# A change to a kernel

A Trainium2 kernel in raw Bass. Each change is traced through the code before it is run; then its result is given, and at the end why.

## The inputs

From the reference program:

~~~python
kernel_name = 'mk_conv_seq_d2_conv_nchw64_d6ac4a'
~~~

The reference program's inputs, by name, type and shape:

~~~text
x: float32 [8, 64, 256, 256]
L0_conv_gauss_kernel: float32 [9, 9]
L0_conv_w1: float32 [64, 32]
L0_conv_b1: float32 [32]
L0_conv_w2: float32 [32, 1]
L0_conv_b2: float32 [1]
L1_conv_Ws: float32 [9, 64]
L1_conv_bs: float32 [9]
L1_conv_W1: float32 [12, 64]
L1_conv_b1: float32 [12]
L1_conv_W2: float32 [576, 12]
L1_conv_b2: float32 [576]
L1_conv_std_ch: float32 [576]
L1_conv_Wc: float32 [64, 64, 3, 3]
L1_conv_bc: float32 [64]
~~~

## The kernel

This version passes the check below. Parts that the changes do not touch are left out, as marked.

~~~python
from contextlib import ExitStack
import numpy as np
import concourse.bass as bass
from concourse import mybir
ALU = mybir.AluOpType
ACT = mybir.ActivationFunctionType
F32 = mybir.dt.float32
BF16 = mybir.dt.bfloat16
AX_X = mybir.AxisListType.X
B, C, H, W = 8, 64, 256, 256
HID, MID = 32, 12
K0, R0 = 9, 4
ROWS = H // 2
BAND = 8
NBAND = ROWS // BAND
COLS = 64
NQ = W // COLS
# ... lines 18 to 20 left out
NV = 2 * NT * NQ
VA = 8
VP = 8
NP = (NV - VA) // VP
FR = 18
XW = W + 2 * R0
ER, EW = ROWS + 4, W + 2
BLK = 2 * NT + 1
TAPS = 9
NC1 = ROWS // 2 + 1
NO1 = ROWS // 2
NPIX = H * W
STD_SPATIAL = 1.4142135623730951 / 3
EPS1 = 1e-10
NPOOL = 5
NDVE = TAPS - NPOOL
FAR = -1.0e30
# ... lines 38 to 43 stand in the diff
    with ExitStack() as ctx:
        def sb(name, shape, dt=F32):
            return ctx.enter_context(nc.sbuf_tensor(name, shape, dt))
        def sem(name):
            return ctx.enter_context(nc.semaphore(name))
        E = sb("image", [128, ER, EW])
        g_neg = sb("g_neg", [128, 2, 64])
        g81_neg = sb("g81_neg", [128, K0 * K0])
# ... lines 52 to 59 left out
        b1_c, b2_c, bs_c, bconv_c, mb1_c = (cols[:, i:i + 1] for i in range(5))
# ... lines 61 to 69 left out
        xreg = sb("xreg", [128, XSLOTS * BAND * XW])
        work = sb("work", [128, 9600])
        def carve(region, start, n):
            assert start + n <= region.shape[1]
            return region[:, start:start + n], start + n
        xr = xreg[:, :].rearrange("p (r w) -> p r w", w=XW)
        at = 0
        xt_f, at = carve(work, at, 2 * BLK * 128)
        xt = xt_f.rearrange("p (n j s c) -> p n j s c", n=2, j=BLK, s=2)
        xb_f, at = carve(work, at, 3 * 384)
        xb = xb_f.rearrange("p (g j o) -> p g j o", g=3, j=3)
        h_f, at = carve(work, at, 512)
        h_sb = h_f[0:2 * HID, :]
        band_f, at = carve(work, at, NBUF * 1024)
        band = band_f.rearrange("p (n g k o) -> p n g k o", n=NBUF, g=NG, k=2)
        rs_sb, at = carve(work, at, 512)
        as_f, at = carve(work, at, 2 * 2 * 64)
        a_st = as_f[0:AROWS, :].bitcast(BF16).rearrange("p (n k o) -> p n k o", n=2, k=2)
        sp_f, at = carve(work, at, 96)
        a_parts = sp_f.bitcast(BF16).rearrange("p (k g v) -> p k g v", k=2, g=3)
        pix_f, at = carve(work, at, 6 * NV)
        ka, kb, a_pix, s_pix, r_pix, res_pix = (pix_f[:, NV * j:NV * j + NV] for j in range(6))
        taps_f, at = carve(work, at, 2 * VP * K0 * K0)
        taps = taps_f.rearrange("p (n v w) -> p n v w", n=2, v=VP)
        junk_f, at = carve(work, at, 2 * K0 * K0)
        junk = junk_f.rearrange("p (n w) -> p n w", n=2)
        graw_sb = work[:, 0:128]
        gin_sb = work[:, 128:256]
        gout_sb = work[:, 256:384]
# ... lines 99 to 106 stand in the diff
        sumb, at = carve(xreg, at, 512)
        tmp_f, at = carve(xreg, at, 1024)
        tmp = tmp_f.rearrange("p (n f) -> p n f", n=2)
        sf_f, at = carve(xreg, at, TAPS * 64)
        sel_sf_sb = sf_f[0:AROWS, :].bitcast(BF16).rearrange("p (t m) -> p t m", t=TAPS)
# ... lines 112 to 119 stand in the diff
        pair_sb = pair_f.rearrange("p (k m) -> p k m", k=2)
        mlp1_sb, at = carve(work, at, MID)
        mb2_sb, at = carve(work, at, TAPS)
        std_sb, at = carve(work, at, TAPS + 1)
        ss_f, at = carve(work, at, 2 * 256)
        sf_st = ss_f[0:AROWS, :].bitcast(BF16).rearrange("p (n f) -> p n f", n=2)
        fs_f, at = carve(work, at, 512)
        fs = fs_f[0:FR, :]
        lifted, at = carve(work, at, 512)
        fx_f, at = carve(work, at, 2 * 72)
        fx = fx_f.rearrange("p (n v t) -> p n v t", n=2, t=TAPS)
        fq_f, at = carve(work, at, 3 * 72)
        fq, fn, fres = (fq_f[:, 72 * j:72 * j + 72] for j in range(3))
        fsum, at = carve(work, at, 8)
        fsd_f, at = carve(work, at, 16)
        fsd = fsd_f.rearrange("p (n v) -> p n v", n=2)
        frec, at = carve(work, at, 8)
        fp_f, at = carve(work, at, 192)
        f_parts = fp_f.bitcast(BF16).rearrange("p (j g v) -> p j g v", j=4, g=3)
        banks = [ctx.enter_context(nc.psum_tensor(f"bank{i}", [128, 512], F32)) for i in range(8)]
# ... lines 140 to 143 left out
        f_ps, conv_ps, small_ps = banks[1], banks[5:7], banks[7]
        fx_ps = banks[2][:, 0:72]
        fst_ps = banks[2][:, 128:384].bitcast(BF16)[0:AROWS]
        const_in = sem("const_in")
        setup_dve = sem("setup_dve")
        setup_pool = sem("setup_pool")
        center_ready = sem("center_ready")
        x_in = [sem(f"x_in{i}") for i in range(XSLOTS)]
        ring_free = sem("ring_free")
        pads_done = sem("pads_done")
        pad16_done = sem("pad16_done")
        h_ready, h_done = sem("h_ready"), sem("h_done")
        ks_ready, k1_done, k2_done, ksq_done, a_ready = (
            sem(n) for n in ("ks_ready", "k1_done", "k2_done", "ksq_done", "a_ready"))
        taparg_done, tapexp_done, s_ready, s_act, r_ready = (
            sem(n) for n in ("taparg_done", "tapexp_done", "s_ready", "s_act", "r_ready"))
        hi_done, res_done, mid_done = ([sem(f"{n}{k}") for k in range(2)] for n in ("hi_done", "res_done", "mid_done"))
        parts_done, parts_turned, stack_done = (
            [sem(f"{n}{k}") for k in range(2)] for n in ("parts_done", "parts_turned", "stack_done"))
        abc_ready, arg_done, exp_done, bands_done = (
            sem(n) for n in ("abc_ready", "arg_done", "exp_done", "bands_done"))
        rs_ready, rs_done, blur_done, e_done = (
            sem(n) for n in ("rs_ready", "rs_done", "blur_done", "e_done"))
        xb_done, xt_ready, xt_done = sem("xb_done"), sem("xt_ready"), sem("xt_done")
        stats_done, mv_done, pair_ready, nd = (
            sem(n) for n in ("stats_done", "mv_done", "pair_ready", "norm_steps"))
        nvar_done, nsd_done, ncoef_done = sem("nvar_done"), sem("nsd_done"), sem("ncoef_done")
        norm_act, norm_dve, sums_dve = sem("norm_act"), sem("norm_dve"), sem("sums_dve")
        pooled_done, mlp1_ready, h12_done, mlp2_ready = (
            sem(n) for n in ("pooled_done", "mlp1_ready", "h12_done", "mlp2_ready"))
        cf_steps, css_done, csd_done = sem("cf_steps"), sem("css_done"), sem("csd_done")
        fpad_done = sem("fpad_done")
        halo_in, l1_const = sem("halo_in"), sem("l1_const")
        f_ready, fs_done, fx_ready, fx_done, fq_done, fsum_done, fsd_done = (
            sem(n) for n in ("f_ready", "fs_done", "fx_ready", "fx_done", "fq_done", "fsum_done", "fsd_done"))
        feps_done, frec_done, fnorm_done, f_hi, f_res, f_mid, f_parts_done, f_turned, f_split = (
            sem(n) for n in ("feps_done", "frec_done", "fnorm_done", "f_hi", "f_res", "f_mid",
# ... lines 181 to 188 stand in the diff
        block = ctx.enter_context(nc.Block())
        def x_loaded(b, i, kk):
            slot = kk % XSLOTS
            per_image = 32 * (5 if slot == 0 else 4)
            return x_in[slot], b * per_image + i * 32 + 32 * (kk // XSLOTS + 1)
        def pieces8(nn):
            first = BAND * nn + R0
            if nn < XSLOTS - 1:
# ... lines 197 to 200 left out
        def hold(eng, *waits):
            values = [(which, eng.to_reg(value)) for which, value in waits]
            eng.wait_ge(const_in, 16 * N_CONST)
            for which, value in values:
                eng.wait_ge(which, value)
        @block.sync
        def _(sp):
# ... lines 208 to 213 left out
            def load_group(b, i, kk):
# ... lines 215 to 218 left out
                for s in range(2):
                    lo, n, at = s * ROWS + BAND * k - R0, BAND, BAND * slot
                    if static and k == 0 and s == 0:
                        lo, n, at = 0, BAND - R0, at + R0
# ... lines 223 to 225 left out
                    sp.dma_start(xr[C * s:C * s + C, at:at + n, R0:R0 + W], src).then_inc(x_in[slot], 16)
            with sp.Fori(0, B) as b:
# ... lines 228 to 230 left out
                def refill(i, kk):
                    hold(sp, (e_done, b * (NBAND * NQ) + i * (4 * NQ) + (kk - 4 + 1) * NQ))
# ... lines 233 to 237 left out
                hold(sp, (e_done, (b + 1) * (NBAND * NQ)))
                for dst, src in ((pair_sb, pair), (wconv_sb, wconv), (mlp1_sb, mlp1), (mlp2_sb, mlp2), (mb2_sb, mb2),
                                 (std_sb[:, 0:TAPS], stdch), (sel_sf_sb.bitcast(mybir.dt.uint16), sel_sf)):
                    sp.dma_start(dst, src).then_inc(l1_const, 16)
                hold(sp, (norm_act, 5 * b + 5), (norm_dve, 3 * b + 3))
                sp.dma_start(E[0:C, ROWS + 2:ROWS + 4, 1:1 + W], E[C:2 * C, 2:4, 1:1 + W]).then_inc(halo_in, 16)
                sp.dma_start(E[C:2 * C, 0:2, 1:1 + W], E[0:C, ROWS:ROWS + 2, 1:1 + W]).then_inc(halo_in, 16)
                with sp.Fori(0, NO1 // 2) as i:
                    for j in range(2):
                        hold(sp, (out_done, b * NO1 + 2 * i + (1 + j)))
                        dst = out[bass.ds(b, 1)].rearrange("a c r w -> (a c) r w")
                        for s in range(2):
                            src = stage[C * s:C * s + C, j, :].rearrange("p (r w) -> p r w", w=W)
                            sp.dma_start(dst[:, bass.ds(i * 4 + (s * ROWS + 2 * j), 2), :], src)\
                              .then_inc(stored[j], 16)
                hold(sp, *((stored[j], (b + 1) * (32 * NO1 // 2)) for j in range(2)))
        @block.tensor
        def _(pe):
# ... lines 256 to 260 left out
            def hidden(b, i, nn, q):
# ... lines 262 to 265 left out
                for ring, row, n in parts:
                    src = xr[:, ring:ring + n, R0 + COLS * q:R0 + COLS * q + COLS]
                    mm = pe.matmul(dst[:, :, row:row + n, :], w1_sb[:, :],
                                   src.rearrange("p r (g c) -> p g r c", c=8), start=True, stop=True)
                mm.then_inc(h_ready, 1)
            def width(b, i, nn, q):
# ... lines 272 to 274 left out
                for t in range(NT):
                    v = 2 * (NT * q + t)
                    mm = pe.matmul(k_ps[:, v:v + 2], h_sb[:, 128 * t:128 * t + 128], w2_sb[:, :],
                                   start=True, stop=True)
                if q == NQ - 1:
                    mm.then_inc(ks_ready, 1)
# ... lines 281 to 286 left out
            def turn_blocks(b, i, nn, q, g):
                turn = 12 * nn + 3 * q + g
                if not (isinstance(i, int) and 48 * i + turn == 0):
                    pe.wait_ge(xt_done, b * 192 + i * 48 + turn)
                pe.wait_ge(xb_done, b * 192 + i * 48 + (nn * 12 + q * 3 + g + 1))
                for j in range(3):
                    mm = pe.transpose(xt_ps[:, 128 * j:128 * j + 128], xb[:, g, j, :], ident_sb[:, :])
                mm.then_inc(xt_ready, 1)
            def spread_a(b, i, nn, u, fresh=False):
# ... lines 296 to 300 left out
                for t in range(NT):
                    v = 2 * (NT * q + t) + s
                    mm = pe.matmul(abc_ps[u % 2][:, 128 * t:128 * t + 128],
                                   sel_a_sb[:, v:v + 1].to_broadcast([AROWS, 128]), a_st[:, nn % 2, 0, :],
                                   start=True, stop=True)
                mm.then_inc(abc_ready, 1)
            def spread_r(b, i, nn, q, first):
# ... lines 308 to 311 left out
                for t in range(NT):
                    for s in range(2):
                        v = 2 * (NT * q + t) + s
                        mm = pe.matmul(rs_ps[C * s:C * s + C, 128 * t:128 * t + 128],
                                       sel_a_sb[:, v:v + 1].to_broadcast([AROWS, C]), a_st[:, nn % 2, 1, :],
                                       start=True, stop=True)
                mm.then_inc(rs_ready, 1)
            def blur(b, i, nn, u, first, blocks):
# ... lines 320 to 327 left out
                for j in range(*blocks):
                    lo, hi = max(0, 128 * j - 64), min(128 * NG, 128 * j + 64)
                    out_lo, out_hi = max(0, 64 * (j - 1)), min(64 * NG, 64 * (j + 1))
                    mm = pe.matmul(low_ps[q % 2][C * s:C * s + C, out_lo:out_hi], xt[:, q % 2, j, s, :],
                                   moving[:, lo:hi], start=(j == 0), stop=(j == BLK - 1),
                                   skip_group_check=True)
                if blocks[1] == BLK:
                    mm.then_inc(bands_done, 1)
            def band_steps(b, i, nn, last):
                first = isinstance(i, int) and 4 * i + nn == 0
                for u in range(UB):
                    q = u // 2
                    nq, nb = (q + 1, nn) if q + 1 < NQ else (0, nn + 1)
                    more = not (last and q + 1 == NQ)
# ... lines 342 to 344 left out
                    if u == 1 and not last:
                        width(b, i, nn + 1, NQ - 1)
                    if u == 3 and not last:
                        turn_parts(b, i, nn + 1, 0)
                    if more:
                        turn_blocks(b, i, nb, nq, 0 if u % 2 == 0 else 2)
                    if u + 3 < UB:
                        spread_a(b, i, nn, u + 3)
# ... lines 353 to 364 stand in the diff
                        mlp(b, i, nn + 1, 3)
            def mlp(b, i, nn, q):
                if q == 0:
                    pe.wait_ge(*x_loaded(b, i, nn + 1))
                    if isinstance(i, int) and 4 * i + nn + 1 == NBAND:
                        pe.wait_ge(pad16_done, b + 1)
                else:
                    width(b, i, nn, q - 1)
                hidden(b, i, nn, q)
            def filters(b, i, kk):
                if not (isinstance(i, int) and 4 * i + kk == 0):
                    pe.wait_ge(fs_done, b * NC1 + i * 4 + kk)
                rows = E[:, bass.ds(i * 8 + (2 * kk + 1), 2), 1:1 + W] if not isinstance(i, int) else \
                    E[:, 8 * i + 2 * kk + 1:8 * i + 2 * kk + 3, 1:1 + W]
                pe.matmul(f_ps[0:FR, :], ws_sb[:, :], rows, start=True, stop=True).then_inc(f_ready, 1)
            def turn_filters(b, i, kk):
# ... lines 381 to 383 left out
                hold(pe, *waits)
                for j in range(4):
                    mm = pe.transpose(fx_ps[:, FR * j:FR * j + FR], fs[:, 128 * j:128 * j + 128],
                                      ident_sb[0:FR, 0:FR])
                mm.then_inc(fx_ready, 1)
            def turn_split(b, i, kk):
# ... lines 390 to 394 left out
                for j in range(4):
                    mm = pe.transpose(fst_ps[:, 128 * j:128 * j + 128],
                                      f_parts[:, j].rearrange("p g v -> p (g v)"), ident16_sb[:, :])
                mm.then_inc(f_turned, 1)
            def spread_filter(b, i, kk, t, fresh):
                if t == 0:
                    pe.wait_ge(f_split, b * NC1 + i * 4 + (kk + 1))
                if not (fresh and t < 3):
                    pe.wait_ge(prod_done, b * (NC1 * TAPS) + i * (4 * TAPS) + (kk * TAPS + t - 2))
                pe.matmul(spread_ps[t % 3][:, :], sel_sf_sb[:, t, :], sf_st[:, kk % 2, :],
                          start=True, stop=True).then_inc(spread_ready, 1)
            def conv_tap(b, i, kk, t):
                if t == 0:
                    if isinstance(i, int) and 4 * i + kk == 1:
# ... lines 409 to 428 stand in the diff
                if k is None or k + 2 < NC1:
# ... lines 430 to 438 stand in the diff
            with pe.Fori(0, B) as b:
                pe.wait_ge(pads_done, 3 * b + 3)
                pe.wait_ge(setup_pool, 4)
                pe.wait_ge(*x_loaded(b, 0, 0))
                pe.wait_ge(*x_loaded(b, 0, 1))
                for q in range(NQ):
                    hidden(b, 0, 0, q)
                    width(b, 0, 0, q)
                for g in range(3):
                    turn_blocks(b, 0, 0, 0, g)
# ... lines 449 to 476 left out
                for t in range(TAPS):
                    mm = pe.matmul(small_ps[:, 16 + t:17 + t], mlp2_sb[:, t, :], h12_c, start=True, stop=True)
                mm.then_inc(mlp2_ready, 1)
                turn_filters(b, 0, 1)
                pe.wait_ge(fpad_done, b + 1)
                turn_split(b, 0, 0)
                l1_step(b, 0, 0)
                for kk in range(1, 5):
                    l1_step(b, 0, kk)
                with pe.Fori(1, 15) as i:
                    for kk in range(1, 5):
# ... lines 488 to 494 stand in the diff
            act.wait_ge(const_in, 16 * N_CONST)
            def relu(b, i, nn, q):
                act.wait_ge(h_ready, b * 64 + i * 16 + (nn * 4 + q + 1))
                act.activation(h_sb, h_ps[0:2 * HID, :], ACT.Relu,
                               bias=b1_c[0:2 * HID]).then_inc(h_done, 1)
            def square(b, i, nn):
                act.wait_ge(k2_done, b * NBAND + i * 4 + (nn + 1))
                act.activation(ka, kb, ACT.Square, scale=float(4.5 ** -0.5)).then_inc(ksq_done, 1)
# ... lines 503 to 510 left out
            def tap_weights(b, i, nn, k):
                act.wait_ge(taparg_done, b * (NBAND * NP) + i * (4 * NP) + (nn * NP + k + 1))
                t = taps[:, k % 2].rearrange("p v w -> p (v w)")
                act.activation(t, t, ACT.Exp).then_inc(tapexp_done, 1)
            def keep_r(b, i, nn, q, first):
# ... lines 516 to 518 left out
                act.activation(rs_sb, rs_ps[:, :], ACT.Copy).then_inc(rs_done, 1)
            def keep_block(b, i, nn, q, g):
                act.wait_ge(xt_ready, b * 192 + i * 48 + (nn * 12 + q * 3 + g + 1))
                act.activation(xt[:, q % 2, 3 * g:3 * g + 3, :, 0:C],
                               xt_ps[:, 0:384].rearrange("p (j s c) -> p j s c", j=3, s=2),
                               ACT.Copy).then_inc(xt_done, 1)
# ... lines 525 to 528 left out
            def band_steps(b, i, nn, last):
                first = isinstance(i, int) and 4 * i + nn == 0
                for u in range(UB):
                    q = u // 2
                    nq, nb = (q + 1, nn) if q + 1 < NQ else (0, nn + 1)
                    more = not (last and q + 1 == NQ)
                    if more:
                        keep_block(b, i, nb, nq, 0 if u % 2 == 0 else 2)
                    if u + 2 < UB:
# ... lines 538 to 549 stand in the diff
                        relu(b, i, nn + 2, u - 5)
                    if u == 1 and not last:
                        square(b, i, nn + 1)
                    if 3 <= u < 3 + NP and not last:
                        tap_weights(b, i, nn + 1, u - 3)
                    if 3 <= u < 7 and not last:
                        weight_sums(b, i, nn + 1, (u - 3) * VA // 4, (u - 2) * VA // 4)
            def filt_bias(b, i, kk):
                act.wait_ge(f_ready, b * NC1 + i * 4 + (kk + 1))
                if not (isinstance(i, int) and 4 * i + kk == 0):
                    act.wait_ge(fx_ready, b * NC1 + i * 4 + kk)
                act.activation(fs, f_ps[0:FR, :], ACT.Identity, bias=bs_c[0:FR],
                               scale=STD_SPATIAL).then_inc(fs_done, 1)
            def filt_square(b, i, kk):
                act.wait_ge(fx_ready, b * NC1 + i * 4 + (kk + 1))
                act.activation(fx[:, kk % 2].rearrange("p v t -> p (v t)"), fx_ps, ACT.Copy).then_inc(fx_done, 1)
# ... lines 566 to 572 left out
            def filt_split(b, i, kk):
# ... lines 574 to 576 left out
                v = fn.rearrange("p (j v) -> p j v", j=4)
                act.activation(f_parts[:, :, 0, 0:FR], v, ACT.Copy).then_inc(f_hi, 1)
                act.wait_ge(f_res, b * NC1 + i * 4 + (kk + 1))
                act.activation(f_parts[:, :, 1, 0:FR], fres.rearrange("p (j v) -> p j v", j=4), ACT.Copy)\
                   .then_inc(f_mid, 1)
            def filt_keep(b, i, kk):
                act.wait_ge(f_turned, b * NC1 + i * 4 + (kk + 1))
                act.activation(sf_st[:, kk % 2, :], fst_ps, ACT.Copy).then_inc(f_split, 1)
# ... lines 585 to 596 stand in the diff
                    filt_square(b, i, kk + 2)
                    filt_sqrt(b, i, kk + 2)
                if k + 1 < NC1:
                    filt_keep(b, i, kk + 1)
                lift(b, i, kk)
            with act.Fori(0, B) as b:
                for q in range(NQ):
                    relu(b, 0, 0, q)
                square(b, 0, 0)
                for g in range(3):
                    keep_block(b, 0, 0, 0, g)
# ... lines 608 to 626 left out
                for j in range(5):
                    rows = E[:, 2 + 16 * j:18 + 16 * j, 1:1 + W]
                    act.activation(rows, rows, ACT.Identity, bias=nmr_c, scale=rstd_c,
                                   accum_out=sums[:, j:j + 1]).then_inc(norm_act, 1)
                act.wait_ge(mlp1_ready, b + 1)
                act.activation(h12_c, small_ps[0:MID, 8:9], ACT.Relu, bias=mb1_c[0:MID],
# ... lines 633 to 639 left out
                filt_square(b, 0, 1)
                filt_sqrt(b, 0, 1)
                filt_split(b, 0, 0)
                filt_keep(b, 0, 0)
                for kk in range(5):
                    l1_step(b, 0, kk)
                with act.Fori(1, 15) as i:
                    for kk in range(1, 5):
# ... lines 648 to 653 stand in the diff
            gflat = g_neg[:, :, :].rearrange("p k o -> p (k o)")
            dve.tensor_tensor(gflat, graw_sb, gin_sb, ALU.mult).then_inc(setup_dve, 1)
            dve.tensor_scalar(g81_neg[:, :], g81_neg[:, :], -1.0, None, ALU.mult).then_inc(setup_dve, 1)
            wv = ws_sb[:, :].rearrange("p (s t) -> p s t", t=TAPS)
            dve.tensor_reduce(wmean, wv, AX_X, ALU.add).then_inc(nd, 1)
            dve.wait_ge(setup_dve, 2)
            dve.scalar_tensor_tensor(gflat, gflat, -1.0, gout_sb, ALU.mult, ALU.add).then_inc(setup_dve, 1)
            dve.wait_ge(nd, 1)
            dve.tensor_scalar(wmean, wmean, -1.0 / TAPS, None, ALU.mult).then_inc(nd, 1)
            dve.wait_ge(nd, 2)
            dve.tensor_tensor(wv, wv, wmean.unsqueeze(2).to_broadcast([128, 2, TAPS]), ALU.add)\
# ... lines 665 to 670 left out
            def width_a(b, i, nn):
                dve.wait_ge(ks_ready, b * NBAND + i * 4 + (nn + 1))
                dve.tensor_scalar(ka, k_ps, b2_c, 0.0, ALU.add, ALU.max).then_inc(k1_done, 1)
                dve.wait_ge(k1_done, b * NBAND + i * 4 + (nn + 1))
                dve.tensor_scalar(kb, ka, 20.0, 1.0, ALU.mult, ALU.add).then_inc(k2_done, 1)
# ... lines 676 to 692 left out
            def tap_argument(b, i, nn, k):
                if not (isinstance(i, int) and 4 * i + nn == 0 and k < 2):
                    dve.wait_ge(s_ready, b * (NBAND * NP) + i * (4 * NP) + (nn * NP + k - 1))
                dve.tensor_tensor(taps[:, k % 2], g81_neg[:, :].unsqueeze(1).to_broadcast([128, VP, K0 * K0]),
                                  a_pix[:, VA + VP * k:VA + VP * k + VP].unsqueeze(2).to_broadcast([128, VP, K0 * K0]),
                                  ALU.mult).then_inc(taparg_done, 1)
            def tap_sum(b, i, nn, k):
                dve.wait_ge(tapexp_done, b * (NBAND * NP) + i * (4 * NP) + (nn * NP + k + 1))
                dve.tensor_reduce(s_pix[:, VA + VP * k:VA + VP * k + VP], taps[:, k % 2], AX_X, ALU.add).then_inc(s_ready, 1)
# ... lines 702 to 719 left out
            def enhance(b, i, nn, q):
# ... lines 721 to 724 left out
                def place(row, n):
                    r0 = BAND * nn + row + 2
                    rows = slice(4 * BAND * i + r0, 4 * BAND * i + r0 + n) if isinstance(i, int) else \
                        bass.ds(i * (4 * BAND) + r0, n)
                    return E[:, rows, 1 + c0:1 + c0 + COLS].rearrange("p r (g c) -> p g r c", c=8)
# ... lines 730 to 733 left out
                for ring, row, n in pieces8(nn % XSLOTS):
                    res = xr[:, ring:ring + n, R0 + c0:R0 + c0 + COLS].rearrange("p r (g c) -> p g r c", c=8)
                    op = dve.tensor_tensor(place(row, n), place(row, n), res, ALU.add)
# ... lines 737 to 739 left out
                rows = slice(4 * BAND * i + r0, 4 * BAND * i + r0 + BAND) if isinstance(i, int) else \
                    bass.ds(i * (4 * BAND) + r0, BAND)
                at = slice(16 * i + 4 * nn + q, 16 * i + 4 * nn + q + 1) if isinstance(i, int) else \
                    bass.ds(i * 16 + (4 * nn + q), 1)
                dve.bn_stats(stats[:, at, :].rearrange("p a s -> p (a s)"), E[:, rows, 1 + c0:1 + c0 + COLS])\
# ... lines 745 to 771 left out
            def square_sum(b, i, kk):
# ... lines 773 to 775 left out
                dve.tensor_reduce(fsum, fq.rearrange("p (v t) -> p v t", t=TAPS), AX_X, ALU.add)\
                   .then_inc(fsum_done, 1)
            def reciprocal(b, i, kk):
                n = b * NC1 + i * 4 + (kk + 1)
                dve.wait_ge(fsd_done, n)
                dve.tensor_scalar(fsd[:, kk % 2], fsd[:, kk % 2], EPS1, None, ALU.add).then_inc(feps_done, 1)
                dve.wait_ge(feps_done, n)
                if not (isinstance(i, int) and 4 * i + kk == 0):
                    dve.wait_ge(fnorm_done, b * NC1 + i * 4 + kk)
                dve.reciprocal(frec, fsd[:, kk % 2]).then_inc(frec_done, 1)
            def tap(b, i, kk, t):
# ... lines 787 to 793 stand in the diff
                dy, dx = t // 3, t % 3
                r0 = 2 * kk + dy
                rows = slice(8 * i + r0, 8 * i + r0 + 2) if isinstance(i, int) else bass.ds(i * 8 + r0, 2)
                dve.scalar_tensor_tensor(dst.rearrange("p (r w) -> p r w", w=W),
                                         spread_ps[t % 3][:, :].rearrange("p (r w) -> p r w", w=W),
                                         cf[:, t:t + 1], E[:, rows, dx:dx + W], ALU.mult, ALU.mult)\
                   .then_inc(prod_done, 1)
            def add(b, i, kk, n, src, t):
                dve.wait_ge(prod_done, b * (NC1 * TAPS) + i * (4 * TAPS) + (kk * TAPS + t + 1))
                if n:
# ... lines 804 to 827 stand in the diff
                add(b, i, kk, NDVE - 2, tmp[:, (TAPS - 1) % 2, :], TAPS - 1)
                dve.wait_ge(suma_done, b * ((NPOOL - 1) * NC1) + i * (4 * (NPOOL - 1)) + (NPOOL - 1) * (kk + 1))
                add(b, i, kk, NDVE - 1, suma, TAPS - 1)
            with dve.Fori(0, B) as b:
                width_a(b, 0, 0)
                width_b(b, 0, 0)
                for k in range(NP):
                    tap_argument(b, 0, 0, k)
# ... lines 836 to 850 left out
                hold(dve, (stats_done, b * 64 + 64))
# ... lines 852 to 857 left out
                dve.tensor_tensor(var_c, var_c, pv[:, 1:2], ALU.add).then_inc(nd, 1)
                dve.wait_ge(nd, n0 + 3)
                dve.tensor_scalar(var_c, var_c, 1e-5, None, ALU.add).then_inc(nvar_done, 1)
# ... lines 861 to 865 left out
                for j in range(5, 8):
                    rows = E[:, 2 + 16 * j:18 + 16 * j, 1:1 + W]
                    dve.tensor_scalar(rows, rows, rstd_c, nmr_c, ALU.mult, ALU.add).then_inc(norm_dve, 1)
                for j in range(5, 8):
                    dve.wait_ge(norm_dve, 3 * b + (j - 4))
                    dve.tensor_reduce(sums[:, j:j + 1], E[:, 2 + 16 * j:18 + 16 * j, 1:1 + W],
                                      mybir.AxisListType.XY, ALU.add).then_inc(sums_dve, 1)
                dve.wait_ge(norm_act, 5 * b + 5)
                dve.wait_ge(sums_dve, 3 * b + 3)
                dve.tensor_reduce(pooled_c, sums, AX_X, ALU.add).then_inc(pooled_done, 1)
# ... lines 876 to 878 left out
                dve.tensor_tensor(cc, small_ps[:, 16:16 + TAPS], mb2_sb, ALU.add).then_inc(cf_steps, 1)
                dve.wait_ge(cf_steps, c0 + 1)
                dve.tensor_reduce(cm_c, cc, AX_X, ALU.add).then_inc(cf_steps, 1)
# ... lines 882 to 884 left out
                dve.tensor_scalar(cc, cc, cm_c, None, ALU.add).then_inc(cf_steps, 1)
# ... lines 886 to 888 left out
                dve.tensor_reduce(css_c, cf, AX_X, ALU.add).then_inc(css_done, 1)
                dve.wait_ge(csd_done, b + 1)
                dve.tensor_scalar(csd_c, csd_c, EPS1, None, ALU.add).then_inc(cf_steps, 1)
# ... lines 892 to 909 left out
        def _(pool):
            pool.wait_ge(setup_dve, 4)
            pool.wait_ge(center_ready, 1)
            pool.memset(E[:, 0:2, :], 0.0).then_inc(setup_pool, 1)
            pool.memset(E[:, ER - 2:ER, :], 0.0).then_inc(setup_pool, 1)
            pool.memset(E[:, 2:ER - 2, 0:1], 0.0).then_inc(setup_pool, 1)
            pool.memset(E[:, 2:ER - 2, EW - 1:EW], 0.0).then_inc(setup_pool, 1)
            def pack(b, i, nn, q):
                for g in range(3):
                    first = isinstance(i, int) and 4 * i + nn == 0 and q == 0
                    if not first:
                        hold(pool, (xt_ready, b * 192 + i * 48 + (nn * 12 + q * 3 + g - 2)))
# ... lines 922 to 925 left out
                    for ring, row, n in parts:
                        src = xr[:, ring:ring + n, c0:c0 + 24].rearrange("p r (j c) -> p j r c", c=8)
                        op = pool.tensor_copy(dst[:, :, row:row + n, :], src)
                    op.then_inc(xb_done, 1)
            def band_steps(b, i, nn, last):
                for q in range(NQ):
                    nq, nb = (q + 1, nn) if q + 1 < NQ else (0, nn + 1)
                    if nq == 0 and not last:
                        pool.wait_ge(*x_loaded(b, i, nb + 1))
                        if isinstance(i, int) and 4 * i + nb + 1 == NBAND:
                            pool.wait_ge(pad16_done, b + 1)
                    if not (last and nq == 0):
                        pack(b, i, nb, nq)
                    if isinstance(i, int) and 4 * i + nn == 13 and q == 0:
                        hold(pool, (e_done, b * 64 + 13 * NQ), (xb_done, b * 192 + (13 * 12 + 6)))
                        pool.memset(xr[C:2 * C, R0:BAND, R0:R0 + W], 0.0).then_inc(pad16_done, 1)
# ... lines 942 to 955 left out
            def sum_a(b, i, kk):
                p0 = b * (NC1 * TAPS) + i * (4 * TAPS) + kk * TAPS
                s0 = b * ((NPOOL - 1) * NC1) + i * (4 * (NPOOL - 1)) + (NPOOL - 1) * kk
                pool.wait_ge(prod_done, p0 + 2)
                if not (isinstance(i, int) and 4 * i + kk == 0):
                    pool.wait_ge(sumb_done, b * (NDVE * NC1) + i * (4 * NDVE) + NDVE * kk)
                pool.tensor_tensor(suma, prod[:, 0, :], prod[:, 1, :], ALU.add).then_inc(suma_done, 1)
                for t in range(2, NPOOL):
                    pool.wait_ge(prod_done, p0 + (t + 1))
                    pool.wait_ge(suma_done, s0 + (t - 1))
# ... lines 966 to 974 stand in the diff
                sum_a(b, i, kk)
                leaky(b, i, kk)
            with pool.Fori(0, B) as b:
                hold(pool, (ring_free, b + 1))
                pool.memset(xr[:, :, 0:R0], 0.0).then_inc(pads_done, 1)
                pool.memset(xr[:, :, R0 + W:XW], 0.0).then_inc(pads_done, 1)
                pool.memset(xr[0:C, 0:R0, R0:R0 + W], 0.0).then_inc(pads_done, 1)
                hold(pool, (pads_done, 3 * b + 3), x_loaded(b, 0, 0), x_loaded(b, 0, 1))
                pack(b, 0, 0, 0)
                for nn in range(4):
                    band_steps(b, 0, nn, False)
                with pool.Fori(1, 3) as i:
                    for nn in range(4):
                        band_steps(b, i, nn, False)
# ... lines 989 to 1003 stand in the diff
                    for kk in range(1, 5):
# ... lines 1005 to 1012 stand in the diff
    u = ir[:, None] - r[None, :]
    index = np.zeros((128, 2, 64), np.int64)
    inside = np.zeros((128, 2, 64), bool)
    for kind in range(2):
        v = (ic[:, None] - c[None, :]) + 8 * kind
        ok = (u >= 0) & (u < K0) & (v >= 0) & (v < K0)
        inside[:, kind] = ok
        index[:, kind] = np.where(ok, u * K0 + v, 0)
    return index.reshape(128, 128), inside.reshape(128, 128)
def _layout(i):
    f = np.float32
    index, inside = _window_index()
    d = {"x": np.asarray(i["x"])}
    d["graw"] = np.asarray(i["L0_conv_gauss_kernel"]).reshape(-1)[index]
    d["gin"] = inside.astype(f)
    d["gout"] = np.where(inside, f(0), f(FAR)).astype(f)
    d["g81"] = np.broadcast_to(np.asarray(i["L0_conv_gauss_kernel"]).reshape(1, K0 * K0), (128, K0 * K0))
    sel = np.zeros((AROWS, NV), np.uint16)
# ... lines 1031 to 1034 left out
    d["ident16"] = np.where(np.eye(128, dtype=bool), np.uint16(BF16_ONE), np.uint16(0))
    d["ident"] = np.eye(128, dtype=f)
    w1 = np.zeros((128, 2 * HID), f)
    w2 = np.zeros((2 * HID, 2), f)
    for s in range(2):
        w1[C * s:C * s + C, HID * s:HID * s + HID] = np.asarray(i["L0_conv_w1"])
        w2[HID * s:HID * s + HID, s] = np.asarray(i["L0_conv_w2"])[:, 0]
    d["w1"], d["w2"] = w1, w2
    pair = np.zeros((128, 2, 128), f)
    for m in range(128):
        pair[m, 0, m] = pair[(m + 64) % 128, 0, m] = 0.5
        pair[m, 1, m], pair[(m + 64) % 128, 1, m] = 0.5, -0.5
    d["pair"] = pair
    ws = np.zeros((128, FR), f)
    bs = np.zeros((FR, 1), f)
    center = np.zeros((FR, FR), f)
    sel_sf = np.zeros((AROWS, TAPS, 128), np.uint16)
    for s in range(2):
        r = slice(TAPS * s, TAPS * s + TAPS)
        ws[C * s:C * s + C, r] = np.asarray(i["L1_conv_Ws"]).T
        bs[r, 0] = np.asarray(i["L1_conv_bs"])
        center[r, r] = np.eye(TAPS, dtype=f) - f(1.0 / TAPS)
        for g in range(3):
# ... lines 1058 to 1068 stand in the diff
    small[0:C, 3] = small[C:, 3] = np.asarray(i["L1_conv_bc"])
    small[0:MID, 4] = np.asarray(i["L1_conv_b1"])
    d["small"] = small
    d["mlp1"] = np.concatenate([np.asarray(i["L1_conv_W1"]).T] * 2, axis=0)
    w2t = np.asarray(i["L1_conv_W2"]).reshape(C, TAPS, MID).transpose(2, 1, 0)
    d["mlp2"] = np.concatenate([w2t, w2t], axis=2)
    d["mb2"] = np.concatenate([np.asarray(i["L1_conv_b2"]).reshape(C, TAPS)] * 2, axis=0)
    d["stdch"] = np.concatenate([np.asarray(i["L1_conv_std_ch"]).reshape(C, TAPS)] * 2, axis=0)
    return d
_ORDER = ["x", "graw", "gin", "gout", "g81", "sel_a", "ident", "ident16", "w1", "w2", "pair", "ws", "bs", "center",
          "sel_sf", "wconv", "small", "mlp1", "mlp2", "mb2", "stdch"]
def kernel(**inputs):
# ... lines 1081 to 1085 left out
    for name in _ORDER:
        a = np.ascontiguousarray(laid[name])
        arrays[f"in_{name}"] = a
        args[name] = nc.dram_tensor(f"in_{name}", a.shape, mybir.dt.from_np(a.dtype), kind="ExternalInput").ap()
    o = nc.dram_tensor("out_0", (B, C, H, W), F32, kind="ExternalOutput").ap()
# ... lines 1091 to 1093 left out
~~~

## The check

Each version is built for the chip and then run in the instruction-level simulator with its race detector on. The run must end, and the outputs must be finite and agree with the reference within bounds. A version can fail by a data race, a semaphore race, a deadlock, NaN or inf, wrong values, a read of memory that it has not written, or a refusal by the build. The simulator fills memory that was never written with NaN and refuses most reads of bytes that still belong to an earlier tile. The race detector takes semaphore waits and drains, with what follows from them, as order. Queue order serves between TensorE's matmuls and transposes, except in the row-tile case below; on another engine it does not order a compute instruction's write after an earlier compute instruction's read, whatever the distance. It also counts as data races, when nothing orders them, two engines on one PSUM bank and 32-partition quadrant, reads included; two matmuls from different row tiles of one tiling mode into one bank and quadrant; and two Pool instructions in which different Q7 cores both read or both write the same 16 partitions, the cores being counted from each operand's start partition. A wait on an engine's compute instruction covers its earlier compute instructions. Most reads of SBUF or PSUM bytes last written under another tensor's name are refused, padding included.

## Change 1, to the kernel above

~~~diff
--- before.py
+++ after.py
@@ -38,6 +38,9 @@
 BF16_ONE = 0x3F80
 AROWS = 96
 XSLOTS = 4
+YSLOTS = 4
+CONV_AT = (0, 1, 3, 5, 6, 8)
+CTAPS = 6
 NBUF = 3
 def build(nc, x, graw, gin, gout, g81, sel_a, ident, ident16, w1, w2, pair, ws, bs, center,
           sel_sf, wconv, small, mlp1, mlp2, mb2, stdch, out):
@@ -99,8 +102,8 @@
         center_sb = work[0:FR, 1536:1536 + FR]
         bs_raw = work[0:FR, 1700:1701]
         at = 0
-        y1_f, at = carve(xreg, at, 8 * EW)
-        y1 = y1_f.rearrange("p (r w) -> p r w", w=EW)
+        y1_f, at = carve(xreg, at, YSLOTS * 2 * EW)
+        y1 = y1_f.rearrange("p (n s w) -> p n s w", n=YSLOTS, s=2)
         p_f, at = carve(xreg, at, NPOOL * 512)
         prod = p_f.rearrange("p (n f) -> p n f", n=NPOOL)
         suma, at = carve(xreg, at, 512)
@@ -112,8 +115,9 @@
         stage_f, at = carve(xreg, at, 1024)
         stage = stage_f.rearrange("p (n f) -> p n f", n=2)
         at = 0
-        wconv_f, at = carve(work, at, TAPS * 128)
-        wconv_sb = wconv_f.rearrange("p (t m) -> p t m", t=TAPS)
+        wconv_f, at = carve(work, at, CTAPS * 128)
+        wconv_sb = wconv_f.rearrange("p (t m) -> p t m", t=CTAPS)
+        leaked, at = carve(work, at, 512)
         mlp2_f, at = carve(work, at, TAPS * 128)
         mlp2_sb = mlp2_f[0:MID, :].rearrange("p (t m) -> p t m", t=TAPS)
         pair_f, at = carve(work, at, 256)
@@ -181,8 +185,8 @@
                              "f_parts_done", "f_turned", "f_split"))
         spread_ready, prod_done, suma_done, sumb_done = (
             sem(n) for n in ("spread_ready", "prod_done", "suma_done", "sumb_done"))
-        y1_ready, y1_edge, conv_ready, out_done = (
-            sem(n) for n in ("y1_ready", "y1_edge", "conv_ready", "out_done"))
+        leaked_done, y1_ready, y1_edge, conv_ready, conv_kept, out_done = (
+            sem(n) for n in ("leaked_done", "y1_ready", "y1_edge", "conv_ready", "conv_kept", "out_done"))
         lifted_done = sem("lifted_done")
         stored = [sem("stored0"), sem("stored1")]
         N_CONST = 13
@@ -353,12 +357,12 @@
                     elif not last:
                         spread_a(b, i, nn + 1, u + 3 - UB)
                     blur(b, i, nn, u, first, (5, BLK))
-                    if more and u % 2 == 0:
-                        turn_blocks(b, i, nb, nq, 1)
                     if u % 2 == 0 and u:
                         spread_r(b, i, nn, q - 1, first and u == 2)
                     elif u == 0 and not first:
                         spread_r(b, i, nn - 1, NQ - 1, False)
+                    if more and u % 2 == 0:
+                        turn_blocks(b, i, nb, nq, 1)
                     if u >= 5 and not (isinstance(i, int) and 4 * i + nn + 2 >= NBAND):
                         mlp(b, i, nn + 2, u - 5)
                     if u == 0 and not last:
@@ -409,20 +413,16 @@
                         pe.wait_ge(y1_edge, 4 * b + 3)
                         pe.wait_ge(l1_const, 112 * (b + 1))
                     if not (isinstance(i, int) and 4 * i + kk < 3):
-                        pe.wait_ge(out_done, b * NO1 + i * 4 + (kk - 2))
+                        pe.wait_ge(conv_kept, b * NO1 + i * 4 + (kk - 2))
                 if t == 3:
                     pe.wait_ge(y1_ready, b * NC1 + i * 4 + (kk + 1))
                     if isinstance(i, int) and 4 * i + kk == NO1:
                         pe.wait_ge(y1_edge, 4 * b + 4)
-                dy, dx = t // 3, t % 3
-                r = (2 * ((kk - 1) % 4) + dy) % 8
-                cp = conv_ps[kk % 2]
-                for row, n in ([(0, 2)] if r < 7 else [(0, 1), (1, 1)]):
-                    ring = (r + row) % 8
-                    mm = pe.matmul(cp[:, W * row:W * row + W * n], wconv_sb[:, t, :],
-                                   y1[:, ring:ring + n, dx:dx + W],
-                                   start=(t == 0), stop=(t == TAPS - 1), skip_group_check=True)
-                if t == TAPS - 1:
+                pair, dx = t // 3, t % 3
+                mm = pe.matmul(conv_ps[kk % 2][:, :], wconv_sb[:, t, :],
+                               y1[:, (kk - 1 + pair) % YSLOTS, :, dx:dx + W],
+                               start=(t == 0), stop=(t == CTAPS - 1))
+                if t == CTAPS - 1:
                     mm.then_inc(conv_ready, 1)
             def l1_step(b, i, kk):
                 k = 4 * i + kk if isinstance(i, int) else None
@@ -430,9 +430,9 @@
                     filters(b, i, kk + 2)
                 for t in range(TAPS):
                     spread_filter(b, i, kk, t, fresh=(k == 0))
-                    if k is None or k >= 2:
-                        conv_tap(b, i, kk - 1, t)
-                    if t == 1 and (k is None or k + 2 < NC1):
+                    if t in CONV_AT and (k is None or k >= 2):
+                        conv_tap(b, i, kk - 1, CONV_AT.index(t))
+                    if t == 3 and (k is None or k + 2 < NC1):
                         turn_filters(b, i, kk + 2)
                     if t == 5 and (k is None or k + 1 < NC1):
                         turn_split(b, i, kk + 1)
@@ -488,7 +488,7 @@
                         l1_step(b, i, kk)
                 for kk in range(1, 5):
                     l1_step(b, 15, kk)
-                for t in range(TAPS):
+                for t in range(CTAPS):
                     conv_tap(b, 15, 4, t)
         @block.scalar
         def _(act):
@@ -538,12 +538,12 @@
                         weights(b, i, nn, u + 2)
                     elif not last:
                         weights(b, i, nn + 1, u + 2 - UB)
-                    if more and u % 2 == 0:
-                        keep_block(b, i, nb, nq, 1)
                     if u % 2 == 0 and u:
                         keep_r(b, i, nn, q - 1, first and u == 2)
                     elif u == 0 and not first:
                         keep_r(b, i, nn - 1, NQ - 1, False)
+                    if more and u % 2 == 0:
+                        keep_block(b, i, nb, nq, 1)
                     if u == 0 and not last:
                         relu(b, i, nn + 1, 3)
                     if u >= 5 and not (isinstance(i, int) and 4 * i + nn + 2 >= NBAND):
@@ -585,12 +585,37 @@
             def lift(b, i, kk):
                 act.wait_ge(sumb_done, b * (NDVE * NC1) + i * (4 * NDVE) + (kk * NDVE + NDVE))
                 if not (isinstance(i, int) and 4 * i + kk == 0):
-                    act.wait_ge(y1_ready, b * NC1 + i * 4 + kk)
+                    act.wait_ge(leaked_done, b * NC1 + i * 4 + kk)
                 act.activation(lifted, sumb, ACT.Relu, scale=-0.9).then_inc(lifted_done, 1)
+            def pair_rows(b, i, kk):
+                act.wait_ge(leaked_done, b * NC1 + i * 4 + (kk + 1))
+                if not (isinstance(i, int) and 4 * i + kk < YSLOTS):
+                    act.wait_ge(conv_ready, b * NO1 + i * 4 + (kk - 3))
+                for s in range(2):
+                    for r in range(2):
+                        if isinstance(i, int) and (4 * i + kk, s, r) in ((0, 0, 0), (NC1 - 1, 1, 1)):
+                            continue
+                        op = act.activation(y1[C * r:C * r + C, kk % YSLOTS, s, 1:1 + W],
+                                            leaked[C * s:C * s + C, W * r:W * r + W], ACT.Copy)
+                op.then_inc(y1_ready, 1)
+            def keep_conv(b, i, kk):
+                act.wait_ge(conv_ready, b * NO1 + i * 4 + kk)
+                if not (isinstance(i, int) and 4 * i + kk < 3):
+                    act.wait_ge(stored[(kk - 1) % 2], b * (16 * NO1) + i * 64 + 32 * ((kk - 1) // 2))
+                for s in range(2):
+                    for r in range(2):
+                        op = act.activation(stage[C * s:C * s + C, (kk - 1) % 2, W * r:W * r + W],
+                                            conv_ps[kk % 2][C * r:C * r + C, W * s:W * s + W], ACT.Identity,
+                                            bias=bconv_c[C * r:C * r + C])
+                op.then_inc(conv_kept, 1)
             def l1_step(b, i, kk):
                 k = 4 * i + kk if isinstance(i, int) else 0
                 if k + 2 < NC1:
                     filt_bias(b, i, kk + 2)
+                if not isinstance(i, int) or k >= 3:
+                    keep_conv(b, i, kk - 2)
+                if not isinstance(i, int) or k >= 1:
+                    pair_rows(b, i, kk - 1)
                 if k + 1 < NC1:
                     filt_split(b, i, kk + 1)
                 if k + 2 < NC1:
@@ -648,6 +673,9 @@
                         l1_step(b, i, kk)
                 for kk in range(1, 5):
                     l1_step(b, 15, kk)
+                pair_rows(b, 15, 4)
+                keep_conv(b, 15, 3)
+                keep_conv(b, 15, 4)
         @block.vector
         def _(dve):
             dve.wait_ge(const_in, 16 * N_CONST)
@@ -787,7 +815,7 @@
                 k0 = b * (NC1 * TAPS) + i * (4 * TAPS) + kk * TAPS
                 dve.wait_ge(spread_ready, k0 + (t + 1))
                 if t == NPOOL and not (isinstance(i, int) and 4 * i + kk == 0):
-                    dve.wait_ge(y1_ready, b * NC1 + i * 4 + kk)
+                    dve.wait_ge(leaked_done, b * NC1 + i * 4 + kk)
                 if t > NPOOL + 2:
                     dve.wait_ge(sumb_done, b * (NDVE * NC1) + i * (4 * NDVE) + (NDVE * kk + t - NPOOL - 2))
                 dst = prod[:, t, :] if t < NPOOL else sumb if t == NPOOL else tmp[:, t % 2, :]
@@ -804,24 +832,20 @@
                     dve.wait_ge(sumb_done, b * (NDVE * NC1) + i * (4 * NDVE) + (NDVE * kk + n))
                 dve.tensor_tensor(sumb, sumb, src, ALU.add).then_inc(sumb_done, 1)
             def final(b, i, kk):
-                dve.wait_ge(conv_ready, b * NO1 + i * 4 + kk)
-                if not (isinstance(i, int) and 4 * i + kk < 3):
-                    dve.wait_ge(stored[(kk - 1) % 2], b * (16 * NO1) + i * 64 + 32 * ((kk - 1) // 2))
+                dve.wait_ge(conv_kept, b * NO1 + i * 4 + kk)
                 r0 = 2 * kk
                 rows = slice(8 * i + r0, 8 * i + r0 + 2) if isinstance(i, int) else bass.ds(i * 8 + r0, 2)
-                dve.scalar_tensor_tensor(stage[:, (kk - 1) % 2, :].rearrange("p (r w) -> p r w", w=W),
-                                         conv_ps[kk % 2][:, :].rearrange("p (r w) -> p r w", w=W),
-                                         bconv_c, E[:, rows, 1:1 + W], ALU.add, ALU.add)\
-                   .then_inc(out_done, 1)
+                rows_out = stage[:, (kk - 1) % 2, :].rearrange("p (r w) -> p r w", w=W)
+                dve.tensor_tensor(rows_out, rows_out, E[:, rows, 1:1 + W], ALU.add).then_inc(out_done, 1)
             def l1_step(b, i, kk):
                 k = 4 * i + kk if isinstance(i, int) else None
                 for t in range(TAPS):
                     tap(b, i, kk, t)
                     if t == 0 and (k is None or k + 1 < NC1):
                         reciprocal(b, i, kk + 1)
-                    if t == 1 and (k is None or k >= 3):
+                    if t == 6 and (k is None or k >= 3):
                         final(b, i, kk - 2)
-                    if t == 4 and (k is None or k + 2 < NC1):
+                    if t == 6 and (k is None or k + 2 < NC1):
                         square_sum(b, i, kk + 2)
                     if t > NPOOL + 1:
                         add(b, i, kk, t - NPOOL - 2, tmp[:, (t - 1) % 2, :], t - 1)
@@ -966,9 +990,9 @@
                     pool.tensor_tensor(suma, suma, prod[:, t, :], ALU.add).then_inc(suma_done, 1)
             def leaky(b, i, kk):
                 pool.wait_ge(lifted_done, b * NC1 + i * 4 + (kk + 1))
-                r = 2 * (kk % 4)
-                pool.tensor_tensor(y1[:, r:r + 2, 1:1 + W], sumb.rearrange("p (r w) -> p r w", w=W),
-                                   lifted.rearrange("p (r w) -> p r w", w=W), ALU.add).then_inc(y1_ready, 1)
+                if not (isinstance(i, int) and 4 * i + kk == 0):
+                    pool.wait_ge(y1_ready, b * NC1 + i * 4 + kk)
+                pool.tensor_tensor(leaked, sumb, lifted, ALU.add).then_inc(leaked_done, 1)
             def l1_step(b, i, kk):
                 if not (isinstance(i, int) and 4 * i + kk == NC1 - 1):
                     split_f(b, i, kk + 1)
@@ -989,15 +1013,14 @@
                 for nn in range(4):
                     band_steps(b, 3, nn, nn == 3)
                 hold(pool, (e_done, b * 64 + 64))
-                pool.memset(y1[:, :, 0:1], 0.0).then_inc(y1_edge, 1)
-                pool.memset(y1[:, :, EW - 1:EW], 0.0).then_inc(y1_edge, 1)
+                pool.memset(y1[:, :, :, 0:1], 0.0).then_inc(y1_edge, 1)
+                pool.memset(y1[:, :, :, EW - 1:EW], 0.0).then_inc(y1_edge, 1)
+                pool.memset(y1[0:C, 0, 0, 1:1 + W], 0.0).then_inc(y1_edge, 1)
                 pool.memset(f_parts[:, :, :, FR:32], 0.0).then_inc(fpad_done, 1)
                 split_f(b, 0, 0)
                 split_f(b, 0, 1)
                 sum_a(b, 0, 0)
                 leaky(b, 0, 0)
-                hold(pool, (y1_ready, b * NC1 + 1))
-                pool.memset(y1[0:C, 0:1, 1:1 + W], 0.0).then_inc(y1_edge, 1)
                 for kk in range(1, 5):
                     l1_step(b, 0, kk)
                 with pool.Fori(1, 15) as i:
@@ -1005,8 +1028,8 @@
                         l1_step(b, i, kk)
                 for kk in range(1, 5):
                     l1_step(b, 15, kk)
-                hold(pool, (y1_ready, b * NC1 + NC1), (suma_done, (b + 1) * ((NPOOL - 1) * NC1)))
-                pool.memset(y1[C:2 * C, 1:2, 1:1 + W], 0.0).then_inc(y1_edge, 1)
+                hold(pool, (conv_ready, b * NO1 + (NO1 - 3)), (leaked_done, b * NC1 + NC1))
+                pool.memset(y1[C:2 * C, 0, 1, 1:1 + W], 0.0).then_inc(y1_edge, 1)
 def _window_index():
     p, o = np.arange(128), np.arange(64)
     ir, ic, r, c = p // 8, p % 8, o // 8, o % 8
@@ -1058,11 +1081,15 @@
             for t in range(TAPS):
                 sel_sf[32 * g + TAPS * s + t, t, C * s:C * s + C] = BF16_ONE
     d["ws"], d["bs"], d["center"], d["sel_sf"] = ws, bs, center, sel_sf
-    wc = np.zeros((128, TAPS, 128), f)
-    for s in range(2):
-        wc[C * s:C * s + C, :, C * s:C * s + C] = \
-            np.asarray(i["L1_conv_Wc"]).transpose(1, 2, 3, 0).reshape(C, TAPS, C)
-    d["wconv"] = wc
+    wc = np.zeros((2, C, 2, 3, 2, C), f)
+    taps = np.asarray(i["L1_conv_Wc"]).transpose(1, 2, 3, 0)
+    for pair in range(2):
+        for row in range(2):
+            for o in range(2):
+                ky = 2 * pair + row - o
+                if 0 <= ky < 3:
+                    wc[row, :, pair, :, o, :] = taps[:, ky]
+    d["wconv"] = wc.reshape(128, CTAPS, 128)
     small = np.zeros((128, 5), f)
     small[0:HID, 0] = small[HID:2 * HID, 0] = np.asarray(i["L0_conv_b1"])
     small[:, 1] = np.asarray(i["L0_conv_b2"])[0]
~~~

### Trace

1. Hunks in order.
- Constants: `YSLOTS`, `CONV_AT`, `CTAPS`.
- `y1` in `xreg` becomes [128, 4, 2, 258].
- `work`: `wconv_sb` has 6 taps, `leaked` (512) is new, and later carves shift.
- Semaphores `leaked_done` and `conv_kept` are added.
- PE and ACT band steps: `spread_r`/`keep_r` move before block 1.
- PE: `conv_tap`, its schedule, `turn_filters` at t=3, and the tail loop.
- ACT: `lift` wait, new `pair_rows` and `keep_conv`, and the tail.
- DVE: `tap` wait, `final`, and moved `final`/`square_sum`.
- Pool: `leaky` writes `leaked`; the edge memsets change.
- Host: `wconv` layout.

2. Space. `y1` takes 4·2·258 = 2064 floats, the same as 8·258, so `xreg` does not move. In `work`, 768 + 512 replaces 1152, a shift of 128. The listed L1 carves then end near 4840 of 9600. The host array is (2,64,2,3,2,64) reshaped to [128,6,128], matching the DMA target.

3. Is the convolution algebra right? Step k produces rows 2k-1 and 2k of each half, with row parity r on partitions 64r and half s in the free dimension. Conv k makes rows 2k-2 and 2k-1 from inputs 2k-3 to 2k, which are pairs k-1 and k. Input offset 2·pair+row equals o+ky, and the host uses `ky = 2 * pair + row - o`. Output lands on partition 64·o+c, column 256·s+w. `keep_conv` reads `conv_ps[..][C * r:C * r + C, W * s:...]` into `stage[C * s.., W * r..]`: the proper swap. `stage` slot (k-1)%2 and PSUM bank k%2 stay right for kk=-1 and 0, since 4i is even.

4. Boundary rows. Row -1 is k=0, s=0, r=0; row 256 is k=64, s=1, r=1. `pair_rows` skips exactly those two, and Pool zeroes `y1[0:C, 0, 0]` and `y1[C:2 * C, 0, 1]`; 64%4 = 0. The last memset waits for conv_ready 61; slot 0 held pair 60, last read by conv 61. When (64,1,1) is skipped, `op` is still the (1,0) copy, so the increment exists.

5. Does conv 1 read pair 0 too early? The third `y1_edge` increment formerly followed `y1_ready`; now it comes before any pair is written. At t=0 conv 1 waits only for `y1_edge` 3 and `l1_const`, while t=0..2 read pair 0. Just before, in PE step 2, `spread_filter(b, i, kk, 0)` waits `f_split` ≥ 3. That count comes from `filt_keep(2)` in ACT step 1, which stands after `pair_rows(0)` on ACT. A wait on an engine's compute instruction covers its earlier compute instructions, so pair 0 is ordered. For later k, pair k-1 was waited for at tap 3 of the preceding conv.

6. Reuse of y1 slots. `pair_rows(k)` for k≥4 waits conv_ready ≥ k-3. The old occupant, pair k-4, is read by convs k-4 and k-3. For k=4 (i=1, kk=0) the value is 1; for k=64 it is 61. Pairs 0..3 take fresh slots. Columns 0 and 257 are memset before and never rewritten within the image.

7. `leaked`, `sumb`, `lifted`. `leaky(k)` waits lifted_done k+1 and y1_ready k, so the copies of pair k-1 have read `leaked`. Tap 5 rewrites `sumb` after leaked_done k; that Pool instruction had itself waited on `lift(k-1)`, so both readers are done. `lift(k)` waits leaked_done k before rewriting `lifted`. In image b=1, the L0 `xt` bytes under `leaked` are rewritten only after the SP's final `stored` hold, through conv_kept, out_done and the stores.

8. PSUM. Conv k waits conv_kept ≥ k-2 before its start matmul; `keep_conv(k-2)` is the sole reader of its result, since DVE's `final` no longer touches these banks. One 512-column fp32 output fills one bank, which the Trainium skill's PSUM page allows. `start` on tap 0 clears only that bank, with one group open there.

9. `stage`. `keep_conv(3)` waits stored[0] ≥ 32, which is both DMAs of output 1. Conv 4i waits 64i-32 on stored[1]: 2i-1 outputs, the right count. `final` adds in place after conv_kept, and the store follows out_done. Outputs 1 and 2 of a later image follow the earlier image's full stored count.

10. Is there a cycle among the engines? ACT step k waits for conv k-2 (end of PE step k-1) and leaky(k-1). PE step k-1 at tap 3 needs `pair_rows(k-2)`, from ACT step k-1. PE step k at t=5 needs `pair_rows(k-1)`, placed early in ACT step k, and `turn_split(k+1)` needs `filt_split(k+1)` right after it. ACT then waits for `turn_filters(k+2)` at PE t=3 and for `square_sum` at DVE t=6. DVE t=6 needs spreads 0..6 and conv_kept k-2, already issued by ACT. No edge points to later work. The tail pairs 64, then keeps 63 and 64; conv 64 needs conv_kept 62 and y1_ready 65, both available.

11. L0 reorder. PE and ACT swap in the same way: `spread_r`/`keep_r`, then block 1. Block 1 serves only the next quarter's blur, and `keep_block(0)` still precedes it on ACT. The waits in `spread_r` and `keep_r` are left out; as printed, the rs work for q-1 needs nothing from block 1.

12. Bank 2 holds `fx_ps` and `fst_ps`. `turn_filters(k+2)` follows the f_split wait of step k, so the previous `filt_keep` is over. The order turn_filters before turn_split is kept; the wait inside `turn_split` is left out.

13. Operands. ACT copies read 64 partitions and write 64 with starts at 0 or 64, in SBUF or from PSUM; the bias starts with its input. Pool touches only SBUF. Its final memset starting at partition 64 follows leaked_done 65, which covers earlier Pool work.

14. Forecast: no fault survives. The riskiest new access is conv 1's read of pair 0 without a direct `y1_ready` wait, closed by `pe.wait_ge(f_split, b * NC1 + i * 4 + (kk + 1))`. The remaining doubt lies in the omitted waits of steps 11 and 12.

Verdict before the run: it passes the check (chance of passing: 85 in 100).

### Result

The version passed the check.

## Why change 1 passed

A near version failed with a data race:

~~~text
RaceCondition: Serialization hazard (Pool instruction with Q7 core 4 writing SBUF partitions 64-79 then Pool instruction with Q7 core 0 writing SBUF partitions 64-79): the earlier instruction is Pool instruction #777 and engine Pool is only synchronized with Pool instructions through #776 when the current instruction issues; two Q7 cores both reading, or both writing, the same 16 SBUF partitions at the same time can corrupt data and hang the Pool engine (seen on trn2 hardware). Make the Pool engine wait for the earlier instruction's completion before it issues the current one.
Earlier instruction:
[cut]
~~~

From that version to this one:

~~~diff
--- before.py
+++ after.py
@@ -433,5 +433,5 @@
                     if t in CONV_AT and (k is None or k >= 2):
                         conv_tap(b, i, kk - 1, CONV_AT.index(t))
-                    if t == 1 and (k is None or k + 2 < NC1):
+                    if t == 3 and (k is None or k + 2 < NC1):
                         turn_filters(b, i, kk + 2)
                     if t == 5 and (k is None or k + 1 < NC1):
@@ -844,7 +844,7 @@
                     if t == 0 and (k is None or k + 1 < NC1):
                         reciprocal(b, i, kk + 1)
-                    if t == 1 and (k is None or k >= 3):
+                    if t == 6 and (k is None or k >= 3):
                         final(b, i, kk - 2)
-                    if t == 4 and (k is None or k + 2 < NC1):
+                    if t == 6 and (k is None or k + 2 < NC1):
                         square_sum(b, i, kk + 2)
                     if t > NPOOL + 1:
@@ -1029,5 +1029,5 @@
                 for kk in range(1, 5):
                     l1_step(b, 15, kk)
-                hold(pool, (conv_ready, b * NO1 + (NO1 - 3)))
+                hold(pool, (conv_ready, b * NO1 + (NO1 - 3)), (leaked_done, b * NC1 + NC1))
                 pool.memset(y1[C:2 * C, 0, 1, 1:1 + W], 0.0).then_inc(y1_edge, 1)
 def _window_index():
~~~

The easiest break is at the end of the Pool stream. The last `leaky` writes `leaked` from partition 0 over all 128 partitions, so Q7 core 4 writes 64-79. The closing `pool.memset(y1[C:2 * C, 0, 1, 1:1 + W], 0.0)` starts at partition 64, so core 0 writes 64-79.

The deciding rule is in the message: Pool must be synchronized with the earlier instruction's completion before two cores write the same 16 partitions. The Trainium skill's GPSIMD page agrees that consecutive Pool instructions are no barrier between cores.

Here `(leaked_done, b * NC1 + NC1)` waits for count 65, the last `leaky`. The near version held only `conv_ready` at 61, and conv 61 needs pairs up to 61, hence only `leaked_done` 62. Its message says Pool is synchronized through #776 but not #777. Likely #777 is the last `leaky`: its own wait on `lifted_done` already covers the last `suma` add, through `sumb_done` and DVE's `suma_done` wait. The other two differences move PE and DVE work, neither of them Pool work.

Before the change, `hold(pool, (y1_ready, b * NC1 + NC1), ...)` protected the spot, because `leaky` itself incremented `y1_ready`. The change gave that increment to ACT and `leaked_done` to `leaky`.

The trace in hindsight. The forecast was right. Step 13 decided it: the memset "starting at partition 64 follows leaked_done 65, which covers earlier Pool work". It named the start partition and the closing wait, though not the clash of Q7 cores, and step 14 ranked the `f_split` access above it. Steps 11 and 12 rested partly on left-out waits of `spread_r`, `keep_r` and `turn_split`; the pass settles those doubts for the simulator only. A chip was not run.

To carry over. When a change moves a semaphore's increment from a Pool instruction to another engine, check each Pool wait that used it. A following Pool write that starts at another partition needs Pool to be synchronized with the completion of the last Pool write to those partitions, here by a wait on its new count.
